# A change to a kernel

A Trainium2 kernel in raw Bass. Each change is traced through the code before it is run; then its result is given, and at the end why.

## The inputs

From the reference program:

~~~python
kernel_name = 'mk_early_fusion_d1_tok_img768_r4_b605f3'
~~~

The reference program's inputs, by name, type and shape:

~~~text
x: float32 [32, 3, 96, 96]
txt: float32 [32, 128, 192]
L0_tok_ln_gamma: float32 [3840]
L0_tok_ln_beta: float32 [3840]
L0_tok_W: float32 [192, 3840]
L0_tok_b: float32 [192]
L0_attn_w_key: float32 [512, 192]
L0_attn_w_value: float32 [512, 192]
L0_attn_w_query: float32 [512, 192]
L0_attn_w_gate: float32 [8, 192]
L0_attn_w_out: float32 [192, 512]
L0_ffn_norm_w: float32 [192]
L0_ffn_router_w: float32 [8, 192]
L0_ffn_gate_w: float32 [8, 384, 192]
L0_ffn_up_w: float32 [8, 384, 192]
L0_ffn_down_w: float32 [8, 192, 384]
~~~

## The kernel

This version passes the check below. Parts that the changes do not touch are left out, as marked.

~~~python
import itertools
from contextlib import ExitStack
import concourse.bass as bass
from concourse import mybir
ALU = mybir.AluOpType
ACT = mybir.ActivationFunctionType
AX = mybir.AxisListType
F32 = mybir.dt.float32
F32R = mybir.dt.float32r
BF16 = mybir.dt.bfloat16
I32 = mybir.dt.int32
U32 = mybir.dt.uint32
P = 128
B = 32
D = 192
DH = 96
GRID = 6
NPATCH = GRID * GRID
CH = 3
PARTS = 5
PFEAT = 16 * 16 * PARTS * CH
SEQ = 164
TQ = 4
TILES = SEQ // TQ
PTILES = NPATCH // TQ
CHUNK = 16
HEAD_S = 3 * CHUNK
CT_TILES = CHUNK // TQ
CHUNKS = -(-SEQ // CHUNK)
NH = 8
DK = 64
SPAD = CHUNKS * CHUNK
NE = 8
DE = 384
FC = DE // P
REGION = TILES * P + P
SLOTS = TILES * 2 + NE - 1
TAB = SLOTS + 2
D1 = P
D2 = D - P
LN_EPS = 1e-5
RMS_EPS = 1e-6
DECAY = 0.95
WRITE = 0.1
C_KEY, C_TOK = 0, CHUNKS
C_MASK = C_TOK + TILES
C_EXP = C_MASK + CHUNK
C_SLOT = C_EXP + NE
C_DEST = C_SLOT + TAB
C_PAD = C_DEST + TILES
C_EPS = C_PAD + 2
C_SEL = C_EPS + 2
C_PICK = C_SEL + TQ
C_ALL = C_PICK + CHUNK
WCOLS = 30
WPIECE = (0, 6, 15, 24, 30)
Q_GATE, Q_NORM, Q_GB = 0, 2 * P, 2 * P + 2
Q_STAT = Q_GB + 2 * WCOLS
Q_ALL = Q_STAT + 24
EARLY = (0, 1, 2, 5, 6)
LATE = (3, 4, 7, 8)
DROW = D + 3
TOKENS = B * SEQ
GROUP = 4
LOADS = (0, 1, 2, 4, 8, 12, 16, 20, 24, 28, 32, 36, 40, 41)
LOWER = (0, 7, 14, 21, 28, 35, 41)
LOWER_ORDER = (4, 5, 0, 1, 2, 3)
POOLED = 13
XC = D + NE
AC = XC + NE
DOWN_UNITS = 4
UNITS = DOWN_UNITS + 3 * NE
RING = 3
PATCH_BANK = (0, 1, 5, 6)
PROJ_BANK = (4, 7, 2, 3)
LN_GROUPS = (range(9, 17), range(17, 25), range(25, 33), range(33, 41), EARLY, LATE)
NORMED = tuple(t for g in LN_GROUPS for t in g)
XBUF = 3
TURNS = 2 * CHUNKS
class Steps:
    def __init__(self, eng, sem):
        self.eng, self.sem, self.base, self.n = eng, sem, 0, 0
    def mark(self, ins):
        self.n += 1
        return ins.then_inc(self.sem, 1)
    def wait(self):
        self.eng.wait_ge(self.sem, self.base + self.n)
    def wait_apart(self):
        self.wait()
        self.eng.nop(nofuse=True)
    def link(self, ins):
        self.mark(ins)
        self.wait()
def build(nc, pixels, bands, text, W, bias, attn_w, par, norm_w, router_w, gu_w, down_w, consts, out):
    with ExitStack() as ctx:
# ... lines 96 to 98 left out
        def at(name, shape, dt, offset):
            return nc.alloc_sbuf_tensor_at(name, shape, dt, offset=offset)
        def room(nbytes):
            a = top[0]
            top[0] = a + nbytes + (-nbytes) % 32
            assert top[0] <= nc.sbuf_usable_end, top[0]
            return a
        def sb(name, shape, dt=F32):
            n = 4 if dt != BF16 else 2
            for s in shape[1:]:
                n *= s
            return at(name, shape, dt, room(n))
        def sem(name):
            return ctx.enter_context(nc.semaphore(name))
# ... lines 113 to 148 left out
        xfd = [at(f"xf{p}", [P, CT_TILES, DROW], F32, r_gh + 9280 + 3136 * p) for p in range(XBUF)]
# ... lines 150 to 163 left out
        slotf = sb("slotf", [P, 3, TAB])
        tabf = sb("tabf", [P, TAB, NE])
        ct = sb("ct", [P, 8, NE])
        cti = sb("cti", [P, 2, NE], I32)
# ... lines 168 to 175 left out
        onesb = sb("onesb", [P, P], BF16)
# ... lines 177 to 202 left out
        a2 = sb("a2", [P, CHUNKS, 4])
        nst = [sb(f"nst{i}", [DH, 2, AC]) for i in range(2)]
        z = sb("z", [P, 4, NE])
        top8 = sb("top8", [P, CHUNKS * 4 * 8])
        i8 = sb("i8", [P, 4, 8], U32)
        idxf = sb("idxf", [P, TILES * 2])
        lowx = sb("lowx", [P, TILES])
        rankf = sb("rankf", [P, TILES * 2])
        r_xT0 = room(4096)
        xT = [at("xT0", [DH, 2, 512], F32, r_xT0), at("xT1", [DH, 2, 512], F32, r_gh)]
        tmp = [at(f"tmp{i}", [P, D], F32, r_xT0 + 2048 + 768 * i) for i in range(2)]
        selw = at("selw", [P, (PTILES + 2) * (NPATCH + TQ)], F32, r_xT0)
        selw3 = selw[:].rearrange("p (t s) -> p t s", s=NPATCH + TQ)[:, :, 0:TQ]
        selb = at("selb", [P, PTILES + 2, TQ], F32, r_xT0 + 4 * (PTILES + 2) * (NPATCH + TQ))
        zrow = sb("zrow", [P, DROW])
# ... lines 218 to 220 left out
        ecs = sb("ecs", [P, NE, 5], BF16)
        smask = sb("smask", [P, NE, 5], BF16)
        posu = [sb(f"posu{p}", [P, 8], U32) for p in range(XBUF)]
# ... lines 224 to 226 left out
        disp = nc.dram_tensor("disp", [(NE + 1) * REGION, DROW], F32, kind="Internal").ap()
        ydram = nc.dram_tensor("ydram", [2 * TOKENS + 4 * P, D], F32, kind="Internal").ap()
        bank = [ctx.enter_context(nc.psum_tensor(f"bank{i}", [P, 512], F32)) for i in range(5)]
        pair = ctx.enter_context(nc.psum_tensor("pair", [P, 1024], F32))
        bank += [pair[:, 0:512], pair[:, 512:1024]]
        bank.append(ctx.enter_context(nc.psum_tensor("bank7", [P, 512], F32)))
        pair4 = pair[:].rearrange("p (k w) -> p k w", k=2)[:, :, 0:2 * AC].rearrange("p k (j w) -> p k j w", j=2)
        RK = 2 * AC
# ... lines 235 to 242 left out
        s_pool = sem("pool_steps")
        s_dve, s_low = sem("dve_steps"), sem("lower_results_scaled")
# ... lines 245 to 261 left out
        s_sc, s_sm = sem("scores_mm"), sem("scores_masked")
        s_rt, s_rows = sem("rows_mm"), sem("rows_out")
        s_o, s_h2, s_z, s_nu, s_ns, s_st0 = (sem(n) for n in (
            "attn_mm", "h2_ready", "router_sums", "state_mm", "state_ready", "state_zeroed"))
        s_v2, s_sd2, s_s2, s_xf = sem("var2"), sem("std2"), sem("rstd2"), sem("xf_ready")
        s_e, s_pf, s_pos, s_upd = (sem(n) for n in ("onehots", "prefix_mm", "positions", "residual_ready"))
        s_scat = [[sem(f"scattered{p}_{j}") for j in range(4)] for p in range(XBUF)]
        s_hi, s_lo, s_cnt = sem("expert_high"), sem("expert_low"), sem("counts_ready")
        s_cread, s_tab, s_zf = sem("counts_mm"), sem("table"), sem("tail_zeroed")
        s_xs = [sem(f"xs_in{i}") for i in range(2)]
        s_ys = [sem(f"y_stored{i}") for i in range(2)]
        s_xst, s_xh, s_xlo, s_gu, s_sg, s_hh = (sem(n) for n in (
            "xsT_mm", "xsT_high", "xsT_low", "gate_up_mm", "silu", "hidden"))
        s_ht, s_hth, s_htl, s_dn, s_y = (sem(n) for n in (
# ... lines 276 to 285 left out
        def seat(h):
            return NH // 2 * (h % 2) + h // 2
        def wcol(dr):
            return WPIECE[dr + 1]
# ... lines 290 to 293 left out
            def there(k):
                return "".join(p for p, a in zip(parts, ahead) if 0 <= k + a < SLOTS)
# ... lines 296 to 302 left out
        def of_group(row, g):
            if g < 4:
                return row[:, LN_GROUPS[g][0]:LN_GROUPS[g][-1] + 1]
            if g == 4:
                return row[:, 0:7]
            names = "p (a b) q -> p a b q" if len(row.shape) == 3 else "p (a b) -> p a b"
            return row[:, 3:11].rearrange(names, b=4)[:, :, 0:2]
        def nt(c):
            return min(CT_TILES, TILES - CT_TILES * c)
        def scattered(c):
            return 32 * (c // XBUF)
        def unit(n):
            k = n - DOWN_UNITS
            return None if k < 0 else (k // 3, k % 3)
        def turn_units(t):
            return range(t * UNITS // TURNS, (t + 1) * UNITS // TURNS)
        def load_results(eng, g):
            a, b = LOADS[g], LOADS[g + 1]
            eng.dma_start(yall4[:, 1, a:b, :], y_rows[:, a:b, 1, :]).then_inc(s_yg[g], 16)
        def load_lower(eng, g):
            a, b = LOWER[g], LOWER[g + 1]
            eng.dma_start(yall4[:, 0, a:b, :], y_rows[:, a:b, 0, :]).then_inc(s_yl[g], 16)
        def store_group(eng, side, t):
            n = min(GROUP, TILES - t)
            eng.wait_ge(s_fin, t + n)
            for q in (2 * side, 2 * side + 1):
                eng.dma_start(out_q[q][:, t:t + n, :], hres3[32 * q:32 * q + 32, t:t + n, :]).then_inc(s_out[side], 16)
        head_bank = (bank[0][:, 0:4 * HEAD_S], bank[2][:, P:P + 4 * HEAD_S])
        @block.sync
        def _(sp):
            def weights_in(i):
                a, b = WPIECE[i], WPIECE[i + 1]
                sp.dma_start(wraw[:, a:b, :], W[:, a:b, :]).then_inc(s_wraw[i], 16)
            def pixels_in(i, rows, cols):
                sp.dma_start(imgT[:, rows, cols], pixels[:, rows, cols]).then_inc(s_img[i], 16)
# ... lines 338 to 366 left out
            for r in range(2 * NE):
                if r >= RING:
                    sp.wait_ge(s_lo, DOWN_UNITS + 3 * ((r - RING) // 2) + (r - RING) % 2 + 2)
                for half in range(2):
                    sp.dma_start(ring[r % RING][64 * half:64 * half + 64, :], gu_w[P:D, r // 2, r % 2]).then_inc(s_rawr[r % RING], 16)
            sp.dma_start(disp[NE * REGION:NE * REGION + P, :], zrow[:]).then_inc(s_zf, 16)
            sp.wait_ge(s_cnt, 1)
            for e in range(NE):
                n = sp.value_load(cti[0:1, 1, e:e + 1], min_val=0, max_val=TILES * P)
                sp.dma_start(disp[bass.ds(n + e * REGION, P), :], zrow[:]).then_inc(s_zf, 16)
            sp.wait_ge(s_zf, 16 * (NE + 1))
            sp.wait_ge(s_tab, 1)
            for p in range(XBUF):
                for j in range(4):
                    n = len([c for c in range(p, CHUNKS, XBUF) if 4 * c + j < TILES])
                    sp.wait_ge(s_scat[p][j], 32 * n)
            def load_slot(s, b, first=False):
                if not first:
                    sp.wait_ge(s_xst, s - 1)
                    sp.wait_ge(s_dest, s - 1)
                row = sp.value_load(tab[0:1, 0, bass.ds(s, 1)], min_val=0, max_val=NE * REGION)
                sp.dma_start(xs[b][:, 0:D], disp[bass.ds(row, P), 0:D]).then_inc(s_xs[b], 16)
                sp.dma_start(xs[b][:, D:2 * P + 3], disp[bass.ds(row, P), D1:DROW]).then_inc(s_xs[b], 16)
            load_slot(0, 0, True)
            load_slot(1, 1, True)
            with sp.Fori(0, SLOTS // 2 - 1) as i:
                for b in range(2):
                    load_slot(2 * i + 2 + b, b)
            if SLOTS % 2:
                load_slot(SLOTS - 1, 0)
            stored = [sp.value_load(cti[0:1, 0, b:b + 1], min_val=16, max_val=16 * ((SLOTS + 1) // 2)) for b in range(2)]
            for b in range(2):
                sp.wait_ge(s_ys[b], stored[b])
            for g in LOWER_ORDER:
                load_lower(sp, g)
            for b in range(2):
                sp.wait_ge(s_ys[b], 16 * ((SLOTS + 1 - b) // 2))
            for g in range(0, len(LOADS) - 1, 2):
                load_results(sp, g)
# ... lines 406 to 410 left out
        def _(act):
# ... lines 412 to 416 left out
            def square(out, src, k):
                nc.scalar.activation(out, src, ACT.Square, accum_out=sc[:, k // 12, k % 12:k % 12 + 1]).then_inc(s_sq, 1)
                act.wait_ge(s_sq, next(square_n))
            def squares(p):
                i, j = p // 3, p % 3
                lines = (0, 1) if i == 0 else (i + 1,)
                if j == 0:
                    for b in lines:
                        act.wait_ge(s_band[b], 16)
                for b in lines:
                    square(sqjunk[:], band[b % 2][:, :, :, 16 * j:16 * j + 32], 12 * j + 3 * b + 1)
                square(sqjunk[:, :, 0:8, 0:16], band[i % 2][:, :, 8:16, 16 * j + 8:16 * j + 24], 12 * j + 3 * i + 2)
                square(sqjunk[:, :, 0:8, 0:16], band[(i + 1) % 2][:, :, 0:8, 16 * j + 8:16 * j + 24], 12 * j + 3 * i + 3)
            def projection(n):
                act.wait_ge(s_k0, n + 1)
                to = (k0T, v0T)[n // 2]
                nc.scalar.copy(to[:, 2 * (n % 2):2 * (n % 2) + 2, HEAD_S:SPAD],
                               bank[PROJ_BANK[n]][:, 0:2 * (SPAD - HEAD_S)].rearrange("p (k s) -> p k s", k=2)).then_inc(s_k0out, 1)
# ... lines 435 to 444 left out
            def std_text(g):
                act.wait_ge(s_v1, g + 1)
                nc.scalar.activation(of_group(std1, g), of_group(mvt[:, :, 1], g), ACT.Sqrt,
                                     bias=cst[:, C_EPS:C_EPS + 1]).then_inc(s_sd1, 1)
            def add_norm(g, part=slice(None)):
                act.wait_ge(s_r1, g + 1)
                for t in LN_GROUPS[g][part]:
                    nc.scalar.activation(hres3[:, t, :], hres3[:, t, :], ACT.Identity, scale=a1[:, t:t + 1],
                                         bias=b1[:, t:t + 1]).then_inc(s_h1, 1)
# ... lines 454 to 478 left out
            def keys(h):
                act.wait_ge(s_kv, h + 1)
                nc.scalar.copy(keysT[:, :, 3:CHUNKS, CHUNK * seat(h):CHUNK * seat(h) + CHUNK],
                               bank[4 + h % 4][0:DH, 0:2 * (SPAD - HEAD_S)].rearrange("p (m c s) -> p m c s", m=2, s=CHUNK)
                               ).then_inc(s_kvout, 1)
# ... lines 484 to 489 left out
            act.wait_ge(s_k0, 5)
            nc.scalar.copy(k0T[:, :, 0:HEAD_S], head_bank[0].rearrange("p (k s) -> p k s", k=4)).then_inc(s_k0head, 1)
            act.wait_ge(s_pick, 2)
            add_norm(5)
# ... lines 494 to 496 left out
            def xT_out(c, half):
                act.wait_ge(s_t, 2 * c + half + 1)
                if c >= 2:
                    act.wait_ge(s_nu, c - 1)
                w = P * min(2, nt(c) - 2 * half)
                nc.scalar.copy(xT[c % 2][:, :, 256 * half:256 * half + w],
                               bank[1][0:DH, :].rearrange("p (m s) -> p m s", m=2)[:, :, 0:w]).then_inc(s_xT, 1)
# ... lines 504 to 509 left out
            def rows(c):
                act.wait_ge(s_rt, c + 1)
                if c >= 2:
                    act.wait_ge(s_nu, c - 1)
                nc.scalar.activation(crow[c % 2][:], bank[7][:, D:D + XC], ACT.Copy,
                                     scale=kgate[:, c:c + 1]).then_inc(s_rows, 1)
                nc.scalar.copy(arow[c % 2][:], bank[7][:, 0:D]).then_inc(s_rows, 1)
            def state_out(c):
                act.wait_ge(s_nu, c)
                nc.scalar.copy(nst[c % 2][:, :, 0:XC], bank[4][0:DH, 0:2 * XC].rearrange("p (m d) -> p m d", m=2)
                               ).then_inc(s_ns, 1)
            def std2(c):
                act.wait_ge(s_v2, c + 1)
                v = mv2[:, 0:nt(c), 1]
                nc.scalar.activation(sq[:, 0, 0:nt(c)], v, ACT.Sqrt, bias=cst[:, C_EPS:C_EPS + 1])
                nc.scalar.activation(sq[:, 1, 0:nt(c)], v, ACT.Sqrt, scale=1.0 + RMS_EPS,
                                     bias=cst[:, C_EPS + 1:C_EPS + 2]).then_inc(s_sd2, 1)
            def norm2(c):
                act.wait_ge(s_s2, c + 1)
                n, x = nt(c), c % XBUF
                if c >= XBUF:
                    for j in range(n):
                        act.wait_ge(s_scat[x][j], scattered(c))
                nc.scalar.copy(xfd[x][:, 0:n, D + 1:DROW],
                               cst[:, C_DEST + 4 * c:C_DEST + 4 * c + n].unsqueeze(2).to_broadcast([P, n, 2]))
                nc.scalar.copy(xfd[x][:, 0:n, D], lowx[:, 4 * c:4 * c + n])
                for j in range(n):
                    nc.scalar.activation(xfd[c % XBUF][:, j, 0:D], hres3[:, 4 * c + j, :], ACT.Identity,
                                         scale=rs[:, c, 1, j:j + 1], bias=bb[:, c, 1, j:j + 1]).then_inc(s_xf, 1)
            def add_norm2(c):
                for j in range(nt(c)):
                    t = hres3[:, 4 * c + j, :]
                    nc.scalar.activation(t, t, ACT.Identity, scale=a2[:, c, j:j + 1],
                                         bias=bb[:, c, 0, j:j + 1]).then_inc(s_upd, 1)
# ... lines 544 to 591 left out
            def step(k, b, parts="xsht"):
                if "x" in parts:
                    act.wait_ge(s_xst, k + 3)
                    nc.scalar.copy(xh[b][:], bank[5][:, 0:2 * P]).then_inc(s_xh, 1)
                if "s" in parts:
                    act.wait_ge(s_gu, k + 2)
                    nc.scalar.activation(sg[1 - b][:], bank[2 * (1 - b)][:, 0:DE], ACT.Silu).then_inc(s_sg, 1)
                if "h" in parts:
                    act.wait_ge(s_ht, k + 1)
                    nc.scalar.copy(hth[b][:], bank[4][:, 0:DE]).then_inc(s_hth, 1)
                if "t" in parts:
                    o = 1 - b
                    act.wait_ge(s_dn, k)
                    if not isinstance(k, int) or k > 2:
                        act.wait_ge(s_y, k - 2)
                    nc.scalar.copy(ylo[o][:], bank[6 + o][:, D:2 * D]).then_inc(s_ylo, 1)
            pipeline(act, step, "xsht", (2, 1, 0, -1), peel=2)
            act.wait_ge(s_wts, 1)
# ... lines 610 to 616 left out
            for b in range(2):
                act.wait_ge(s_ys[b], 16 * ((SLOTS + 1 - b) // 2))
            for g in range(1, len(LOADS) - 1, 2):
                load_results(act, g)
# ... lines 621 to 630 left out
        def _(pool):
            pool.memset(onesf[:], 1.0).then_inc(s_pool, 1)
            pool.memset(ident[:], 0.0).then_inc(s_pool, 1)
            pool.memset(onesb[:], 1.0).then_inc(s_pool, 1)
            pool.memset(ltri[:], 1.0).then_inc(s_pool, 1)
            pool.memset(selw[:], 0.0).then_inc(s_pool, 1)
            pool.wait_ge(s_pool, 5)
            pool.affine_select(out=ident[:], in_=ident[:], compare_op=ALU.not_equal, fill=1.0, base=0,
                               pattern=[[-1, P]], channel_multiplier=1)
            pool.affine_select(out=ltri[:], in_=ltri[:], compare_op=ALU.is_gt, fill=0.0, base=0,
                               pattern=[[1, P]], channel_multiplier=-1).then_inc(s_cons, 1)
            def behind_tensor(i, j):
                if i == CHUNKS:
                    return
                if j == 1:
                    pool.wait_ge(s_o, 2 * i + 1)
                elif j == 2 and nt(i) > 2:
                    pool.wait_ge(s_o, 2 * i + 2)
                elif j == 3 and i + 1 < CHUNKS:
                    pool.wait_ge(s_sc, i + 2)
            def scatter(c):
                pool.wait_ge(s_pos, c + 1)
                for j in range(nt(c)):
                    pool.wait_ge(s_xf, 4 * c + j + 1)
                    behind_tensor(c + 1, j)
                    pool.nop(nofuse=True)
                    for k in range(2):
                        pool.indirect_dma_start(disp, bass.IndirectOffsetOnAxis(
                            ap=posu[c % XBUF][:, 2 * j + k:2 * j + k + 1], axis=0), xfd[c % XBUF][:, j, :], None
                            ).then_inc(s_scat[c % XBUF][j], 16)
            for c in range(CHUNKS):
                scatter(c)
            def store(k, b):
                pool.wait_ge(s_y, k + 1)
                pool.tensor_copy(dnow[b][:], dest[:, bass.ds(k, 1)]).then_inc(s_dnow, 1)
                pool.wait_ge(s_dnow, k + 1)
                pool.nop(nofuse=True)
                pool.indirect_dma_start(ydram, bass.IndirectOffsetOnAxis(ap=dnow[b][:], axis=0),
                                        ysb[b][:], None).then_inc(s_ys[b], 16)
            with pool.Fori(0, SLOTS // 2) as i:
                for b in range(2):
                    store(2 * i + b, b)
            if SLOTS % 2:
                store(SLOTS - 1, 0)
            pool.wait_ge(s_upd, TILES)
            for n in range(TILES - POOLED, TILES):
                pool.wait_ge(s_low, n + 1 - (TILES - POOLED))
                pool.tensor_tensor(hres3[:, n, :], hres3[:, n, :], yall4[:, 0, n, :], ALU.add).then_inc(s_pool, 1)
        @block.tensor
        def _(pe):
# ... lines 681 to 705 left out
            def project(dst, w, hp, a, b):
                for m in range(2):
                    ins = pe.matmul(dst, w[:, m, P * hp:P * hp + P], x0T[:, m, a:b], start=(m == 0), stop=(m == 1))
                return ins
            def values_of(h, m, which):
                o = 64 * (h % 2)
                return ((wq, k0T), (woT, v0T))[which][0][o:o + 64, h // 2, DH * m:DH * m + DH]
            def text_kv(which, hp):
                w = SPAD - HEAD_S
                if hp >= 2:
                    pe.wait_ge((s_kvout, s_vvout)[which], 2 * hp - 2)
                elif which:
                    pe.wait_ge(s_kvout, 2 * hp + 6)
                for m in range(2):
                    for o in range(2):
                        ins = pe.matmul(bank[4 + 2 * (hp % 2) + o][0:DH, w * m:w * m + w], values_of(2 * hp + o, m, which),
                                        (k0T, v0T)[which][64 * o:64 * o + 64, hp, HEAD_S:SPAD], start=True, stop=True)
                        if m:
                            ins.then_inc(s_kv, 1)
            def head_kv(which, hp):
                for m in range(2):
                    for o in range(2):
                        ins = pe.matmul(bank[4 + 2 * which + o][0:DH, 192 * m:192 * m + 192].rearrange(
                                            "p (c f) -> p c f", c=3)[:, :, CHUNK * hp:CHUNK * hp + CHUNK],
                                        values_of(2 * hp + o, m, which), (k0T, v0T)[which][64 * o:64 * o + 64, hp, 0:HEAD_S],
                                        start=True, stop=True)
                        if m:
                            ins.then_inc(s_kv, 1)
            def turn(c, half):
                tiles = range(4 * c + 2 * half, 4 * c + min(nt(c), 2 * half + 2))
                pe.wait_ge(s_h1, 1 + max(NORMED.index(t) for t in tiles))
                if c or half:
                    pe.wait_ge(s_xT, 2 * c + half)
                for jj, t in enumerate(tiles):
                    for m in range(2):
                        ins = pe.transpose(bank[1][0:DH, 256 * m + P * jj:256 * m + P * jj + P],
                                           hres3[:, t, DH * m:DH * m + DH], ident[:])
                ins.then_inc(s_t, 1)
# ... lines 744 to 763 left out
            def pick(t):
                return pe.matmul(bank[2][0:NPATCH, 0:D], selw[:, NPATCH * t:NPATCH * t + NPATCH], hres3[:, t, :],
                                 start=(t == EARLY[0]), stop=False)
# ... lines 767 to 773 left out
            pe.matmul(bank[2][0:NPATCH, 0:D].rearrange("p (m d) -> p m d", m=2),
                      selb[:, 0:PTILES, :].rearrange("p t q -> p (t q)"),
                      onesf[:, 0:DH].unsqueeze(1).to_broadcast([P, 2, DH]), start=False, stop=True).then_inc(s_pick, 1)
            text_kv(1, 0)
            pe.wait_ge(s_prow, 1)
# ... lines 779 to 800 left out
            def rows(c):
                if c:
                    pe.wait_ge(s_rows, 2 * c)
                for k in range(4):
                    pe.transpose(bank[7][:, DH * k:DH * k + DH], (keysT, valsT)[k // 2][:, k % 2, c, :], ident[0:DH, 0:DH])
                for m in range(2):
                    ins = pe.matmul(bank[7][:, 2 * D:2 * D + NE], valsT[:, m, c, :], rwsc[:, m, :],
                                    start=(m == 0), stop=(m == 1))
                ins.then_inc(s_rt, 1)
            def scores(c):
                w = P * nt(c)
                pe.wait_ge(s_xT, 2 * c + (nt(c) + 1) // 2)
                if c:
                    pe.wait_ge(s_sm, c)
                for m in range(2):
                    ins = pe.matmul(bank[0][:, 0:w], keysT[:, m, c, :], xT[c % 2][:, m, 0:w], start=(m == 0), stop=(m == 1))
                ins.then_inc(s_sc, 1)
            def past(c, j):
                o = bank[5 + j // 2][:, AC * (j % 2):AC * (j % 2) + AC]
                for m in range(2):
                    pe.matmul(o, xT[c % 2][:, m, P * j:P * j + P], nst[c % 2][:, m, :], start=(m == 0), stop=False)
            def present(c, j):
                o = bank[5 + j // 2][:, AC * (j % 2):AC * (j % 2) + XC]
                return pe.matmul(o, sm[:, P * j:P * j + P], crow[c % 2][:], start=False, stop=True)
            def ranks(c):
                pe.wait_ge(s_e, c + 1)
                o = bank[6][:, RK:RK + NE * nt(c)]
                pe.matmul(o, ltri[:], eb[:, :, 1:1 + nt(c)], start=True, stop=False)
                pe.matmul(o, onesb[:], ecs[:, :, 0:nt(c)], start=False, stop=True).then_inc(s_pf, 1)
            def state(c):
                pe.wait_ge(s_ns, c + 1)
                for m in range(2):
                    ins = pe.matmul(bank[4][0:DH, XC * m:XC * m + XC], arow[c % 2][:, DH * m:DH * m + DH], crow[c % 2][:],
                                    start=False, stop=True, skip_group_check=True)
                ins.then_inc(s_nu, 1)
# ... lines 836 to 842 left out
            for c in range(CHUNKS):
# ... lines 844 to 848 left out
                    pe.wait_ge(s_z, c)
                if c >= 2:
                    pe.wait_ge(s_pos, c - 1)
                past(c, 0)
                if c:
                    ranks(c - 1)
                pe.wait_ge(s_sm, c + 1)
                last = present(c, 0)
                if nt(c) > 2:
                    past(c, 1)
                    last = present(c, 1)
                last.then_inc(s_o, 1)
                if c + 1 < CHUNKS and nt(c + 1) > 2:
                    turn(c + 1, 1)
                if nt(c) > 2:
# ... lines 864 to 867 left out
                    past(c, 3)
                    present(c, 3).then_inc(s_o, 1)
                if c + 1 < CHUNKS:
                    state(c)
# ... lines 872 to 878 left out
            pe.matmul(bank[6][:, RK + 64:RK + 64 + NE], onesb[:], ecs[:, :, nt(CHUNKS - 1)], start=True, stop=True
                      ).then_inc(s_cread, 1)
            pe.wait_ge(s_lo, UNITS)
            pe.wait_ge(s_tab, 1)
# ... lines 883 to 933 left out
        def _(v):
# ... lines 935 to 956 left out
            def halve(dst, a, n):
                ins = v.tensor_tensor(dst, a[:, 0:n, 0:D], a[:, n:2 * n, 0:D], ALU.add)
                st.link(ins)
# ... lines 960 to 972 left out
            v.tensor_tensor(red[0:1, 1, :], red[0:1, 1, :], biasr[:], ALU.add).then_inc(s_red, 1)
            v.memset(zrow[:], 0.0).then_inc(s_zrow, 1)
            v.wait_ge(s_rw8, 32)
            st.link(v.tensor_tensor(rw8[:], rw8[:], nw8[:], ALU.mult))
            st.link(v.tensor_reduce(rwm[:], rw8[:], AX.X, ALU.add))
            st.link(v.tensor_scalar(rwm[:], rwm[:], 1.0 / D, None, ALU.mult))
            v.tensor_scalar(rw8[:], rw8[:], rwm[:], None, ALU.subtract).then_inc(s_router, 1)
            st.mark(v.memset(eb[:], 0.0))
            st.link(v.memset(smask[:], 1.0))
# ... lines 982 to 1001 left out
            def patch_out(p):
                i, j = p // 3, p % 3
                acc = bank[PATCH_BANK[p % 4]]
                v.wait_ge(s_sq, 4 * min(p + 1, 3) + 3 * max(0, p - 2))
                st.link(v.tensor_reduce(var, sc[:, j, 3 * i + 1:3 * i + 5], AX.X, ALU.add))
                st.link(v.tensor_scalar(var, var, 1.0 / PFEAT, LN_EPS, ALU.mult, ALU.add))
# ... lines 1008 to 1027 left out
            def bn1(tiles, at):
                for t in tiles:
                    st.mark(v.bn_stats(stats[:, t - at, :], hres3[:, t, :]))
                st.wait_apart()
                for t in tiles:
                    ins = v.bn_aggr(mvt[:, t, :], stats[:, t - at, :])
                return ins
            def stats1(g):
                if g == 0:
                    v.wait_ge(s_txt, 16)
                bn1(LN_GROUPS[g], LN_GROUPS[g][0]).then_inc(s_v1, 1)
            def scale1(g):
# ... lines 1040 to 1047 left out
                else:
# ... lines 1049 to 1057 left out
                    v.tensor_tensor(of_group(selb, g), sel.to_broadcast(shape),
                                    b.unsqueeze(g - 2).to_broadcast(shape), ALU.mult).then_inc(s_rsel, 1)
                v.tensor_scalar(a, inv, 1.0, None, ALU.add).then_inc(s_r1, 1)
                st.link(v.tensor_scalar(den, std, 1.0, None, ALU.add))
                st.link(v.reciprocal(den, den))
                st.mark(v.tensor_tensor(decayed, den, tok, ALU.mult))
            for p in range(9):
# ... lines 1065 to 1091 left out
                if p == 4:
                    v.wait_ge(s_attw, 16)
                    st.link(v.tensor_reduce(wqm[:], wq, AX.X, ALU.add))
                    st.link(v.tensor_scalar(wqm[:], wqm[:], 1.0 / D, None, ALU.mult))
                    v.tensor_tensor(wq, wq, wqm[:].unsqueeze(2).to_broadcast([P, 4, D]), ALU.subtract).then_inc(s_wqc, 1)
                if p == 6:
                    v.wait_ge(s_ptok, 6)
# ... lines 1099 to 1110 left out
            def vals(h):
                v.wait_ge(s_kv, NH + h + 1)
                v.tensor_copy(valsT[:, :, 3:CHUNKS, CHUNK * seat(h):CHUNK * seat(h) + CHUNK],
                              bank[4 + h % 4][0:DH, 0:2 * (SPAD - HEAD_S)].rearrange("p (m c s) -> p m c s", m=2, s=CHUNK)
                              ).then_inc(s_vvout, 1)
# ... lines 1116 to 1139 left out
            def mask(c):
                w = P * nt(c)
                v.wait_ge(s_sc, c + 1)
                v.tensor_tensor(sm[:, 0:w].rearrange("p (t b) -> p t b", b=B),
                                bank[0][:, 0:w].rearrange("p (t b) -> p t b", b=B),
                                cst[:, C_MASK:C_MASK + TQ * nt(c)].unsqueeze(2).to_broadcast([P, TQ * nt(c), B]),
                                ALU.mult).then_inc(s_sm, 1)
            def residual(c):
                for j in range(nt(c)):
                    n = 4 * c + j
                    if j % 2 == 0:
                        v.wait_ge(s_o, 2 * c + j // 2 + 1)
                    v.scalar_tensor_tensor(out=hres3[:, n, :], in0=pair4[:, j // 2, j % 2, 0:D], scalar=aD[:, n:n + 1],
                                           in1=hres3[:, n, :], op0=ALU.mult, op1=ALU.add).then_inc(s_h2, 1)
            def sums(c):
                a, b = -(-nt(c) // 2), min(2, nt(c))
                zz = z[:, 0:nt(c), :].rearrange("p (k j) e -> p k j e", k=a)
                st.link(v.tensor_tensor(zz, pair4[:, 0:a, 0:b, D:XC],
                                        aD[:, 4 * c:4 * c + nt(c)].rearrange("p (k j) -> p k j", k=a).unsqueeze(3)
                                        .to_broadcast([P, a, b, NE]), ALU.mult))
                v.tensor_tensor(zz, pair4[:, 0:a, 0:b, XC:AC], zz, ALU.add).then_inc(s_z, 1)
            def stats_2(c):
                v.wait_ge(s_h2, 4 * c + nt(c))
                for j in range(nt(c)):
                    st.mark(v.bn_stats(stats2[:, j, :], hres3[:, 4 * c + j, :]))
                st.wait_apart()
                for j in range(nt(c)):
                    ins = v.bn_aggr(mv2[:, j, :], stats2[:, j, :])
                ins.then_inc(s_v2, 1)
            def picks(c):
# ... lines 1170 to 1177 left out
                st.wait_apart()
                for j in range(n):
                    st.mark(v.max_index(i8[:, j, :], t8[:, j, :], z[:, j, :]))
                st.wait()
                fi = idxf[:, 8 * c:8 * c + 2 * n]
                fi2 = fi.rearrange("p (j k) -> p j k", k=2)
                st.link(v.tensor_copy(fi2, i8[:, 0:n, 0:2]))
                st.mark(v.tensor_tensor(lowx[:, 4 * c:4 * c + n], fi2[:, :, 0], fi2[:, :, 1], ALU.min))
                ohv = oh[:, 0:16 * n]
                st.link(v.tensor_tensor(ohv.rearrange("p (a e) -> p a e", e=NE),
                                        cst[:, C_EXP:C_EXP + NE].unsqueeze(1).to_broadcast([P, 2 * n, NE]),
                                        fi.unsqueeze(2).to_broadcast([P, 2 * n, NE]), ALU.is_equal))
                o4 = ohv.rearrange("p (j k e) -> p j k e", k=2, e=NE)
                st.link(v.tensor_tensor(eb[:, :, 1:1 + n].rearrange("p e j -> p j e"), o4[:, :, 0, :], o4[:, :, 1, :], ALU.add))
# ... lines 1192 to 1194 left out
            def places(c):
                n, x = nt(c), c % XBUF
                v.wait_ge(s_pf, c + 1)
                fi = idxf[:, 8 * c:8 * c + 2 * n]
                rk = rankf[:, 8 * c:8 * c + 2 * n]
                st.link(v.tensor_tensor(ohm[:, 0:16 * n].rearrange("p (j k e) -> p j k e", k=2, e=NE),
                                        oh[:, 0:16 * n].rearrange("p (j k e) -> p j k e", k=2, e=NE),
                                        bank[6][:, RK:RK + NE * n].rearrange("p (e j) -> p j e", e=NE).unsqueeze(2)
                                        .to_broadcast([P, n, 2, NE]), ALU.mult))
                st.link(v.tensor_reduce(rk, ohm[:, 0:16 * n].rearrange("p (a e) -> p a e", e=NE), AX.X, ALU.add))
                if c >= XBUF:
                    for j in range(n):
                        v.wait_ge(s_scat[x][j], scattered(c))
                v.scalar_tensor_tensor(out=posu[x][:, 0:2 * n], in0=fi, scalar=float(REGION), in1=rk,
                                       op0=ALU.mult, op1=ALU.add).then_inc(s_pos, 1)
            def scale2(c):
                n = nt(c)
                v.wait_ge(s_sd2, c + 1)
                st.link(v.reciprocal(rs[:, c, :, 0:n], sq[:, :, 0:n]))
                st.mark(v.tensor_scalar(a2[:, c, 0:n], rs[:, c, 0, 0:n], 1.0, None, ALU.add))
                v.scalar_tensor_tensor(out=bb[:, c, :, 0:n], in0=mv2[:, 0:n, 0].unsqueeze(1).to_broadcast([P, 2, n]),
                                       scalar=-1.0, in1=rs[:, c, :, 0:n], op0=ALU.mult, op1=ALU.mult).then_inc(s_s2, 1)
                v.wait_ge(s_s2, c + 1)
            def low(n):
                v.wait_ge(s_hi, n + 1)
                if unit(n) is None:
                    raw = wd4[:, 6 * n:6 * n + 6, 1, :]
                    ins = v.tensor_tensor(raw, raw.bitcast(F32), wd4[:, 6 * n:6 * n + 6, 0, :].bitcast(F32), ALU.subtract)
                else:
                    e, k = unit(n)
                    if k == 0:
                        raw = wa5[:, e, 1]
                        ins = v.scalar_tensor_tensor(out=raw, in0=raw.bitcast(F32), scalar=nwab[:, 0:1],
                                                     in1=wa5[:, e, 0].bitcast(F32), op0=ALU.mult, op1=ALU.subtract)
                    else:
                        both = wa5[64:P, e, 2, k - 1, :]
                        ins = v.scalar_tensor_tensor(out=both, in0=ring[(2 * e + k - 1) % RING][64:P, :], scalar=nwab[64:P, 1:2],
                                                     in1=both.bitcast(F32), op0=ALU.mult, op1=ALU.subtract)
                ins.then_inc(s_lo, 1)
            mask(0)
            for c in range(CHUNKS):
# ... lines 1236 to 1240 left out
                picks(c)
                if c == 0:
                    mask(1)
                stats_2(c)
                if 0 < c < CHUNKS - 1:
                    mask(c + 1)
                places(c)
                if c < 2:
                    scale2(c)
                if c == 1:
                    for n in turn_units(2):
                        low(n)
                for n in turn_units(2 * c + 1):
                    low(n)
                if c > 1:
                    scale2(c)
            v.wait_ge(s_cread, 1)
            cnt, til, cum, fst, one = (ct[:, k, :] for k in range(5))
            st.mark(v.memset(one, 1.0))
            st.mark(v.tensor_scalar(cnt, bank[6][:, RK + 64:RK + 64 + NE], float(P - 1), None, ALU.add))
            v.tensor_copy(cti[:, 1, :], bank[6][:, RK + 64:RK + 64 + NE]).then_inc(s_cnt, 1)
            st.wait()
            st.link(v.tensor_copy(cti[:, 0, :], cnt))
            st.link(v.tensor_scalar(cti[:, 0, :], cti[:, 0, :], 7, None, ALU.arith_shift_right))
            st.link(v.tensor_copy(til, cti[:, 0, :]))
            st.link(v.tensor_tensor_scan(cum, one, til, 0.0, ALU.mult, ALU.add))
            for b in range(2):
# ... lines 1268 to 1277 left out
            st.link(v.tensor_tensor(slotf[:, 1, :], sl, slotf[:, 1, :], ALU.subtract))
            st.link(v.tensor_scalar(slotf[:, 2, :], slotf[:, 0, :], float(REGION // P), None, ALU.mult))
            st.link(v.tensor_tensor(slotf[:, 1, :], slotf[:, 1, :], slotf[:, 2, :], ALU.add))
            st.link(v.tensor_scalar(slotf[:, 1, :], slotf[:, 1, :], float(P), float(NE * REGION), ALU.mult, ALU.min))
            st.link(v.tensor_scalar(slotf[:, 0, :], slotf[:, 0, :], float(NE - 1), None, ALU.min))
            st.mark(v.tensor_copy(tab[:, 0, :], slotf[:, 1, :]))
            v.tensor_copy(tab[:, 1, :], slotf[:, 0, :]).then_inc(s_tab, 1)
            st.wait()
            t4 = top8[:].rearrange("p (c j e) -> p c j e", j=4, e=8)
            t3 = top8[:, 0:8 * TILES].rearrange("p (n e) -> p n e", e=8)
            st.link(v.tensor_tensor(t4, t4, rs[:, :, 1, :].unsqueeze(3).to_broadcast([P, CHUNKS, 4, 8]), ALU.mult))
            st.link(v.tensor_copy(esum[:], t3[:, :, 0]))
            v.tensor_tensor(t3, t3, esum[:].unsqueeze(2).to_broadcast([P, TILES, 8]), ALU.subtract).then_inc(s_w, 1)
            v.wait_ge(s_exp, 1)
            st.link(v.tensor_reduce(esum[:], t3, AX.X, ALU.add))
            st.link(v.reciprocal(esum[:], esum[:]))
            st.mark(v.tensor_tensor(t3[:, :, 0:2], t3[:, :, 0:2],
                                    esum[:].unsqueeze(2).to_broadcast([P, TILES, 2]), ALU.mult))
            first = idxf[:].rearrange("p (n k) -> p n k", k=2)[:, :, 0]
            st.link(v.tensor_tensor(t3[:, :, 2], first, lowx[:], ALU.is_equal))
            st.link(v.tensor_tensor(t3[:, :, 3], first, lowx[:], ALU.not_equal))
            st.mark(v.tensor_tensor(t3[:, :, 4:6], t3[:, :, 2:4], t3[:, :, 0:2], ALU.mult))
            for k in range(2):
                st.link(v.tensor_tensor(t3[:, :, 6 + k], t3[:, :, 3 - k], t3[:, :, k], ALU.mult))
            w2 = wts[:].rearrange("p (n k) -> p n k", k=2)
            st.mark(v.tensor_tensor(w2[:, :, 0], t3[:, :, 4], t3[:, :, 5], ALU.add))
            v.tensor_tensor(w2[:, :, 1], t3[:, :, 6], t3[:, :, 7], ALU.add).then_inc(s_wts, 1)
            v.wait_ge(s_wts, 1)
            def step(k, b, parts="xght"):
                if "x" in parts:
                    v.wait_ge(s_xst, k + 3)
                    v.scalar_tensor_tensor(out=dest[:, bass.ds(k + 2, 1)], in0=xs[b][:, 2 * P:2 * P + 1],
                                           scalar=slotf[:, 0, bass.ds(k + 2, 1)],
                                           in1=xs[b][:, 2 * P + 1 + b:2 * P + 2 + b],
                                           op0=ALU.not_equal, op1=ALU.add).then_inc(s_dest, 1)
                    v.wait_ge(s_xh, k + 3)
                    v.tensor_tensor(xl[b][:], bank[5][:, 0:2 * P], xh[b][:].bitcast(F32), ALU.subtract).then_inc(s_xlo, 1)
# ... lines 1315 to 1335 left out
                                                   in1=hres3[:, n, :], op0=ALU.mult, op1=ALU.add))
            st.wait()
            for g in range(len(LOADS) - 1):
                a, b = LOADS[g], LOADS[g + 1]
                v.wait_ge(s_scaled, b)
                if b > TILES - POOLED:
                    v.wait_ge(s_pool, 5 + b - (TILES - POOLED))
                v.tensor_tensor(hres3[:, a:b, :], hres3[:, a:b, :], yall4[:, 1, a:b, :], ALU.add).then_inc(s_fin, b - a)
_INS = ['x', 'txt', 'L0_tok_ln_gamma', 'L0_tok_ln_beta', 'L0_tok_W', 'L0_tok_b', 'L0_attn_w_key', 'L0_attn_w_value',
        'L0_attn_w_query', 'L0_attn_w_gate', 'L0_attn_w_out', 'L0_ffn_norm_w', 'L0_ffn_router_w', 'L0_ffn_gate_w',
        'L0_ffn_up_w', 'L0_ffn_down_w']
def shape_constants():
    import numpy as np
# ... lines 1349 to 1366 left out
def lay_out(inputs):
# ... lines 1368 to 1401 left out
    small[:, Q_NORM + 1] = np.tile(inputs["L0_ffn_norm_w"][P:], 2)
# ... lines 1403 to 1418 left out
def kernel(**inputs):
# ... lines 1420 to 1425 left out
    for name in laid:
        a = np.ascontiguousarray(laid[name])
        arrays[f"in_{name}"] = a
        args.append(nc.dram_tensor(f"in_{name}", a.shape, mybir.dt.from_np(a.dtype), kind="ExternalInput").ap())
    args.append(nc.dram_tensor("out_0", (B, SEQ, D), F32, kind="ExternalOutput").ap())
# ... lines 1431 to 1434 left out
~~~

## The check

Each version is built for the chip and then run in the instruction-level simulator with its race detector on. The run must end, and the outputs must be finite and agree with the reference within bounds. A version can fail by a data race, a semaphore race, a deadlock, NaN or inf, wrong values, a read of memory that it has not written, or a refusal by the build. The simulator fills memory that was never written with NaN and refuses most reads of bytes that still belong to an earlier tile.

## Change 1, to the kernel above

~~~diff
--- before.py
+++ after.py
@@ -77,6 +77,9 @@
 NORMED = tuple(t for g in LN_GROUPS for t in g)
 XBUF = 3
 TURNS = 2 * CHUNKS
+UPPER_LATE = range(CHUNKS - XBUF, CHUNKS)
+GUARDED = 4
+POOL_SETUP = 5
 class Steps:
     def __init__(self, eng, sem):
         self.eng, self.sem, self.base, self.n = eng, sem, 0, 0
@@ -206,7 +209,7 @@
         top8 = sb("top8", [P, CHUNKS * 4 * 8])
         i8 = sb("i8", [P, 4, 8], U32)
         idxf = sb("idxf", [P, TILES * 2])
-        lowx = sb("lowx", [P, TILES])
+        lowf = sb("lowf", [P, TILES])
         rankf = sb("rankf", [P, TILES * 2])
         r_xT0 = room(4096)
         xT = [at("xT0", [DH, 2, 512], F32, r_xT0), at("xT1", [DH, 2, 512], F32, r_gh)]
@@ -266,6 +269,7 @@
         s_v2, s_sd2, s_s2, s_xf = sem("var2"), sem("std2"), sem("rstd2"), sem("xf_ready")
         s_e, s_pf, s_pos, s_upd = (sem(n) for n in ("onehots", "prefix_mm", "positions", "residual_ready"))
         s_scat = [[sem(f"scattered{p}_{j}") for j in range(4)] for p in range(XBUF)]
+        s_upper = sem("late_uppers_scattered")
         s_hi, s_lo, s_cnt = sem("expert_high"), sem("expert_low"), sem("counts_ready")
         s_cread, s_tab, s_zf = sem("counts_mm"), sem("table"), sem("tail_zeroed")
         s_xs = [sem(f"xs_in{i}") for i in range(2)]
@@ -371,27 +375,31 @@
                     sp.dma_start(ring[r % RING][64 * half:64 * half + 64, :], gu_w[P:D, r // 2, r % 2]).then_inc(s_rawr[r % RING], 16)
             sp.dma_start(disp[NE * REGION:NE * REGION + P, :], zrow[:]).then_inc(s_zf, 16)
             sp.wait_ge(s_cnt, 1)
+            ends = [sp.value_load(cti[0:1, 1, e:e + 1], min_val=0, max_val=(TILES - 1) * P) for e in range(NE)]
             for e in range(NE):
-                n = sp.value_load(cti[0:1, 1, e:e + 1], min_val=0, max_val=TILES * P)
-                sp.dma_start(disp[bass.ds(n + e * REGION, P), :], zrow[:]).then_inc(s_zf, 16)
-            sp.wait_ge(s_zf, 16 * (NE + 1))
+                sp.dma_start(disp[bass.ds(ends[e] + e * REGION, 2 * P), :].rearrange("(k p) d -> p k d", k=2),
+                             zrow[:].unsqueeze(1).to_broadcast([P, 2, DROW])).then_inc(s_zf, 16)
             sp.wait_ge(s_tab, 1)
             for p in range(XBUF):
                 for j in range(4):
+                    late = [c for c in UPPER_LATE if c % XBUF == p and 4 * c + j < TILES]
                     n = len([c for c in range(p, CHUNKS, XBUF) if 4 * c + j < TILES])
-                    sp.wait_ge(s_scat[p][j], 32 * n)
-            def load_slot(s, b, first=False):
+                    sp.wait_ge(s_scat[p][j], 32 * n - 16 * len(late))
+            def load_slot(s, b, first=False, guarded=False):
                 if not first:
                     sp.wait_ge(s_xst, s - 1)
                     sp.wait_ge(s_dest, s - 1)
                 row = sp.value_load(tab[0:1, 0, bass.ds(s, 1)], min_val=0, max_val=NE * REGION)
+                if guarded:
+                    sp.wait_ge(s_pool, sp.value_load(cti[0:1, 1, s:s + 1], min_val=POOL_SETUP, max_val=POOL_SETUP + 1))
                 sp.dma_start(xs[b][:, 0:D], disp[bass.ds(row, P), 0:D]).then_inc(s_xs[b], 16)
                 sp.dma_start(xs[b][:, D:2 * P + 3], disp[bass.ds(row, P), D1:DROW]).then_inc(s_xs[b], 16)
-            load_slot(0, 0, True)
-            load_slot(1, 1, True)
-            with sp.Fori(0, SLOTS // 2 - 1) as i:
+            for s in range(GUARDED):
+                load_slot(s, s % 2, s < 2, True)
+            sp.wait_ge(s_pool, POOL_SETUP + 1)
+            with sp.Fori(0, (SLOTS - GUARDED) // 2) as i:
                 for b in range(2):
-                    load_slot(2 * i + 2 + b, b)
+                    load_slot(2 * i + GUARDED + b, b)
             if SLOTS % 2:
                 load_slot(SLOTS - 1, 0)
             stored = [sp.value_load(cti[0:1, 0, b:b + 1], min_val=16, max_val=16 * ((SLOTS + 1) // 2)) for b in range(2)]
@@ -532,7 +540,7 @@
                         act.wait_ge(s_scat[x][j], scattered(c))
                 nc.scalar.copy(xfd[x][:, 0:n, D + 1:DROW],
                                cst[:, C_DEST + 4 * c:C_DEST + 4 * c + n].unsqueeze(2).to_broadcast([P, n, 2]))
-                nc.scalar.copy(xfd[x][:, 0:n, D], lowx[:, 4 * c:4 * c + n])
+                nc.scalar.copy(xfd[x][:, 0:n, D], idxf[:, 8 * c:8 * c + 2 * n].rearrange("p (j k) -> p j k", k=2)[:, :, 0])
                 for j in range(n):
                     nc.scalar.activation(xfd[c % XBUF][:, j, 0:D], hres3[:, 4 * c + j, :], ACT.Identity,
                                          scale=rs[:, c, 1, j:j + 1], bias=bb[:, c, 1, j:j + 1]).then_inc(s_xf, 1)
@@ -639,27 +647,26 @@
                                pattern=[[-1, P]], channel_multiplier=1)
             pool.affine_select(out=ltri[:], in_=ltri[:], compare_op=ALU.is_gt, fill=0.0, base=0,
                                pattern=[[1, P]], channel_multiplier=-1).then_inc(s_cons, 1)
-            def behind_tensor(i, j):
-                if i == CHUNKS:
-                    return
-                if j == 1:
-                    pool.wait_ge(s_o, 2 * i + 1)
-                elif j == 2 and nt(i) > 2:
-                    pool.wait_ge(s_o, 2 * i + 2)
-                elif j == 3 and i + 1 < CHUNKS:
-                    pool.wait_ge(s_sc, i + 2)
-            def scatter(c):
+            def scatter(c, j, k, done):
+                pool.indirect_dma_start(disp, bass.IndirectOffsetOnAxis(
+                    ap=posu[c % XBUF][:, 2 * j + k:2 * j + k + 1], axis=0), xfd[c % XBUF][:, j, :], None
+                    ).then_inc(done, 16)
+            for c in range(CHUNKS):
                 pool.wait_ge(s_pos, c + 1)
+                if c == CHUNKS - 1:
+                    pool.wait_ge(s_zf, 16 * (NE + 1))
                 for j in range(nt(c)):
                     pool.wait_ge(s_xf, 4 * c + j + 1)
-                    behind_tensor(c + 1, j)
                     pool.nop(nofuse=True)
-                    for k in range(2):
-                        pool.indirect_dma_start(disp, bass.IndirectOffsetOnAxis(
-                            ap=posu[c % XBUF][:, 2 * j + k:2 * j + k + 1], axis=0), xfd[c % XBUF][:, j, :], None
-                            ).then_inc(s_scat[c % XBUF][j], 16)
-            for c in range(CHUNKS):
-                scatter(c)
+                    scatter(c, j, 0, s_scat[c % XBUF][j])
+                    if c not in UPPER_LATE:
+                        scatter(c, j, 1, s_scat[c % XBUF][j])
+            for c in UPPER_LATE:
+                for j in range(nt(c)):
+                    scatter(c, j, 1, s_upper)
+            pool.wait_ge(s_upper, 16 * sum(nt(c) for c in UPPER_LATE))
+            pool.nop(nofuse=True)
+            pool.memset(selw[:, 0:1], 0.0).then_inc(s_pool, 1)
             def store(k, b):
                 pool.wait_ge(s_y, k + 1)
                 pool.tensor_copy(dnow[b][:], dest[:, bass.ds(k, 1)]).then_inc(s_dnow, 1)
@@ -852,6 +859,9 @@
                 past(c, 0)
                 if c:
                     ranks(c - 1)
+                if c == CHUNKS - 1:
+                    pe.matmul(bank[6][:, RK + 72:RK + 72 + NE], onesb[:], ecs[:, :, nt(c - 1)], start=True, stop=True
+                              ).then_inc(s_cread, 1)
                 pe.wait_ge(s_sm, c + 1)
                 last = present(c, 0)
                 if nt(c) > 2:
@@ -1181,8 +1191,9 @@
                 st.wait()
                 fi = idxf[:, 8 * c:8 * c + 2 * n]
                 fi2 = fi.rearrange("p (j k) -> p j k", k=2)
-                st.link(v.tensor_copy(fi2, i8[:, 0:n, 0:2]))
-                st.mark(v.tensor_tensor(lowx[:, 4 * c:4 * c + n], fi2[:, :, 0], fi2[:, :, 1], ALU.min))
+                st.mark(v.tensor_tensor(fi2[:, :, 0], i8[:, 0:n, 0], i8[:, 0:n, 1], ALU.min))
+                st.mark(v.tensor_tensor(fi2[:, :, 1], i8[:, 0:n, 0], i8[:, 0:n, 1], ALU.max))
+                st.link(v.tensor_tensor(lowf[:, 4 * c:4 * c + n], i8[:, 0:n, 0], i8[:, 0:n, 1], ALU.is_lt))
                 ohv = oh[:, 0:16 * n]
                 st.link(v.tensor_tensor(ohv.rearrange("p (a e) -> p a e", e=NE),
                                         cst[:, C_EXP:C_EXP + NE].unsqueeze(1).to_broadcast([P, 2 * n, NE]),
@@ -1245,6 +1256,9 @@
                 if 0 < c < CHUNKS - 1:
                     mask(c + 1)
                 places(c)
+                if c == CHUNKS - 2:
+                    v.wait_ge(s_cread, 1)
+                    v.tensor_copy(cti[:, 1, :], bank[6][:, RK + 72:RK + 72 + NE]).then_inc(s_cnt, 1)
                 if c < 2:
                     scale2(c)
                 if c == 1:
@@ -1254,11 +1268,10 @@
                     low(n)
                 if c > 1:
                     scale2(c)
-            v.wait_ge(s_cread, 1)
+            v.wait_ge(s_cread, 2)
             cnt, til, cum, fst, one = (ct[:, k, :] for k in range(5))
             st.mark(v.memset(one, 1.0))
             st.mark(v.tensor_scalar(cnt, bank[6][:, RK + 64:RK + 64 + NE], float(P - 1), None, ALU.add))
-            v.tensor_copy(cti[:, 1, :], bank[6][:, RK + 64:RK + 64 + NE]).then_inc(s_cnt, 1)
             st.wait()
             st.link(v.tensor_copy(cti[:, 0, :], cnt))
             st.link(v.tensor_scalar(cti[:, 0, :], cti[:, 0, :], 7, None, ALU.arith_shift_right))
@@ -1281,6 +1294,8 @@
             st.link(v.tensor_scalar(slotf[:, 1, :], slotf[:, 1, :], float(P), float(NE * REGION), ALU.mult, ALU.min))
             st.link(v.tensor_scalar(slotf[:, 0, :], slotf[:, 0, :], float(NE - 1), None, ALU.min))
             st.mark(v.tensor_copy(tab[:, 0, :], slotf[:, 1, :]))
+            v.wait_ge(s_zf, 16 * (NE + 1))
+            st.mark(v.tensor_scalar(cti[:, 1, 0:GUARDED], slotf[:, 0, 0:GUARDED], 1.0, float(POOL_SETUP), ALU.min, ALU.add))
             v.tensor_copy(tab[:, 1, :], slotf[:, 0, :]).then_inc(s_tab, 1)
             st.wait()
             t4 = top8[:].rearrange("p (c j e) -> p c j e", j=4, e=8)
@@ -1293,9 +1308,8 @@
             st.link(v.reciprocal(esum[:], esum[:]))
             st.mark(v.tensor_tensor(t3[:, :, 0:2], t3[:, :, 0:2],
                                     esum[:].unsqueeze(2).to_broadcast([P, TILES, 2]), ALU.mult))
-            first = idxf[:].rearrange("p (n k) -> p n k", k=2)[:, :, 0]
-            st.link(v.tensor_tensor(t3[:, :, 2], first, lowx[:], ALU.is_equal))
-            st.link(v.tensor_tensor(t3[:, :, 3], first, lowx[:], ALU.not_equal))
+            st.mark(v.tensor_copy(t3[:, :, 2], lowf[:]))
+            st.link(v.tensor_scalar(t3[:, :, 3], lowf[:], -1.0, 1.0, ALU.mult, ALU.add))
             st.mark(v.tensor_tensor(t3[:, :, 4:6], t3[:, :, 2:4], t3[:, :, 0:2], ALU.mult))
             for k in range(2):
                 st.link(v.tensor_tensor(t3[:, :, 6 + k], t3[:, :, 3 - k], t3[:, :, k], ALU.mult))
@@ -1339,7 +1353,7 @@
                 a, b = LOADS[g], LOADS[g + 1]
                 v.wait_ge(s_scaled, b)
                 if b > TILES - POOLED:
-                    v.wait_ge(s_pool, 5 + b - (TILES - POOLED))
+                    v.wait_ge(s_pool, POOL_SETUP + 1 + b - (TILES - POOLED))
                 v.tensor_tensor(hres3[:, a:b, :], hres3[:, a:b, :], yall4[:, 1, a:b, :], ALU.add).then_inc(s_fin, b - a)
 _INS = ['x', 'txt', 'L0_tok_ln_gamma', 'L0_tok_ln_beta', 'L0_tok_W', 'L0_tok_b', 'L0_attn_w_key', 'L0_attn_w_value',
         'L0_attn_w_query', 'L0_attn_w_gate', 'L0_attn_w_out', 'L0_ffn_norm_w', 'L0_ffn_router_w', 'L0_ffn_gate_w',
~~~

### Trace

1. Hunks in order.
 - Constants `UPPER_LATE` (chunks 8, 9, 10), `GUARDED` 4, `POOL_SETUP` 5.
 - `lowx` becomes `lowf`, same shape.
 - New semaphore `s_upper`.
 - SP: tail zeroing of `disp` uses earlier counts and 256 rows; waits on `s_zf` and `s_scat` change; four unrolled slots wait on `s_pool` by register.
 - ACT `norm2`: column D comes from `idxf`.
 - Pool: `behind_tensor` removed, late upper scatters, a memset of `selw[:, 0:1]`.
 - PE: a new matmul into bank 6, columns RK+72 to RK+80, with `s_cread`.
 - DVE `picks`: min, max, is_lt. At chunk 9 a counts copy to `cti`. `s_cread` wait becomes 2. A wait on `s_zf` and a write of `cti[:, 1, 0:4]` are added. Weights use `lowf`. The `s_pool` threshold moves by 1.

2. Sizes: SEQ 164 gives TILES 41, CHUNKS 11, nt(10)=1, SLOTS 89, REGION 41*128+128 = 5376. `ends[e]` counts rows through chunk 9, at most 40*128 = 5120. Zeroing 256 rows ends at 5376 = REGION, inside the expert's region. Chunk 10 adds at most 128 rows, so the final count plus 127 stays below `ends + 256`.

3. Can the zeros overwrite real rows? Chunks 0 to 9 land below `ends`. Chunk 10 scatters only after `pool.wait_ge(s_zf, 16 * (NE + 1))`: nine DMAs, 144. Its late upper scatter comes later still. The wait closes it.

4. Does the zeroing deadlock? SP first passes ring load r=15, needing `s_lo` >= 4+3*6+0+2 = 24, so units 0 to 23. Turn 18 is range(22, 24), and turn 2c for c=9 falls in lines 1236-1240, which are left out; turn 19 starts at unit 24. If the unseen lines run even turns there, as the special case `turn_units(2)` at c=1 suggests, unit 23 precedes the chunk-9 copy. In any case, DVE at chunk 10 waits for `s_scat` of chunk 7 only, which Pool issues before its `s_zf` wait. DVE's own `s_zf` wait is after the loop. No cycle appears.

5. Scatter counts. `norm2(8)`, (9), (10) wait for 64, 64, 96, produced by chunks before 8, which still post 32 per tile. SP waits `32 * n - 16 * len(late)`: for p=1, j=0, chunks 1, 4, 7, 10 give 128-16 = 112; produced 96+16. Matches. `s_upper` totals 16*(4+4+1) = 144, and Pool waits for all 144. `posu` and `xfd` of chunks 8, 9, 10 occupy the three different buffers, with no later chunk overwriting them. `xfd` lies at `r_gh`; any expert-phase alias is in left-out lines.

6. May slots run before the late uppers? Expert 0 can only be the minimum of two distinct indices, so all its rows come from k=0. The guard value is min(expert, 1)+5: 5 for expert 0, 6 otherwise. `s_pool` reaches 5 in setup and 6 at the new memset. The `cti` write follows `v.wait_ge(s_zf, ...)`, after SP's `ends` loads, and precedes `s_tab` in the same in-order engine stream. Slots 4 on follow `wait_ge(s_pool, 6)`. The loop has (89-4)//2 = 42 trips, slots 4 to 87, then slot 88. Final pooled waits 6 + b - 28 match 13 further increments.

7. Does the Pool memset hit live data? `selw[:, 0:1]` shares bytes with `xT0[:, 0, 0]`, which chunk 10 uses. Pool has passed `s_pos` 11, which follows `s_pf` 11 and hence `ranks(10)` on PE, after `scores(10)` and `past(10, 0)`. Matmuls complete in program order, as the Trainium skill states for the TensorEngine. The printed aliases are closed.

8. Routing values. `idxf` now holds (min, max); `oh` and `places` derive from it consistently. `lowf` = (first < second) equals the old `first == lowx`, and 1-`lowf` the old complement. `st.link` after the three marked ops waits for all of them. ACT reads `idxf` after `s_s2`, which follows on DVE. Column D carries the same minimum. Values hold.

9. New matmul at PE chunk 10: after `past(10, 0)` and `ranks(9)` it writes `bank[6][:, 488:496]` (RK = 416), reading `ecs[:, :, 4]`. Picks(10) cannot overwrite `ecs` first, since DVE waits `s_cread` 1 before leaving chunk 9. The start flag clears bits in bank 6, but chunk 10 has no tiles in that bank, and `ranks(9)` is complete as a group. Its numbers are sound provided the scan in `picks` (partly left out) has the form that the final count read already needs.

10. Who reads bank 6 meanwhile? `ranks(9)` posts `s_pf` = 10 on its second matmul; the very next PE instruction is the new matmul into bank 6. DVE `places(9)` does `v.wait_ge(s_pf, c + 1)` and then reads `bank[6][:, RK:RK + NE * n]`, columns 416 to 448, all 128 partitions. No wait stands between the increment and the new matmul, and `v.wait_ge(s_cread, 1)` comes only after `places(9)`. So a TensorE write and a VectorE read share one bank and all quadrants with no order. Are disjoint columns enough? The Trainium skill states that a different address in the same bank and quadrant still collides, so columns do not separate them.

11. Is it only a matter of timing? DVE after `s_e` 10 runs `stats_2(9)` before `places(9)`, so the matmul will often be over first; `mask(10)` was issued at c=9 too. That is likelihood, not order. Elsewhere the printed kernel keeps banks apart: `s_o` is raised only after both tiles of bank 5, and `rows` waits for both copies out of bank 7. Whether the old count matmul waited for `places(10)` is in lines 872-878, left out.

12. Remaining operands: the zero DMA repeats its source with step 0, which is legal, and its destination rows are named once each. `tensor_scalar` into int32 and U32 inputs to min and max are ordinary DVE forms. Removing `behind_tensor` drops waits on `s_o` and `s_sc`; the scatter's own data are still covered by `s_pos` and `s_xf`.

13. Weighing: dataflow, counts, bounds and semaphores close. The one open place is bank 6 at chunk 10, where the unguarded matmul can coincide with the read in `places(9)`. If the detector judges order by bank, that is met first; if it judges by bytes, the version would pass. The forecast is a PSUM bank conflict, with a pass a substantial alternative.

Verdict before the run: it fails with a data race (chance of passing: 45 in 100).

### Result

The version failed with a data race.

~~~text
PsumBankConflict: PSUM bank conflict (core 0): DVE READ(pair) and the earlier PE WRITE(pair) both use PSUM bank 6, partitions 0-31, and nothing orders them: the earlier instruction is PE instruction #664 and engine DVE is only synchronized with PE instructions through #663.
Prior Instruction I-2743 :  PE Matmult out=[dt.float32@pair_set+1000:[[1024, 128], [1, 8]]] in=[dt.bfloat16@ecs_152_set+4:[[40, 128], [5, 8]], dt.bfloat16@onesb_111_set:[[128, 128], [1, 128]]] start_tensor_calc=True stop_tensor_calc=True tile_size=(128, 128) tile_position=(0, 0)  update:S[counts_mm]++1
Current Instruction I-4529 : DVE TensorTensor wait:S[prefix_mm]>=10 out=[dt.float32@ohm_150_set:[[64, 128], [1, 64]]] in=[dt.float32@oh_149_set:[[64, 128], [1, 64]], dt.float32@pair_set+928:[[1024, 128], [1, 4], [0, 2], [4, 8]]] op=AluOpType.mult  update:S[dve_steps]++1
~~~

## Trying a fix

Step 10 found it: PE #664 is the `RK + 72` matmul, writing `pair` column 1000; the DVE read from column 928 is `places(9)`, released by `prefix_mm` 10, PE #663. The matmul needs that read finished: `s_pos` 10, posted at the end of `places(9)`.

~~~diff
--- before.py
+++ after.py
@@ -861,4 +861,5 @@
                     ranks(c - 1)
                 if c == CHUNKS - 1:
+                    pe.wait_ge(s_pos, c)
                     pe.matmul(bank[6][:, RK + 72:RK + 72 + NE], onesb[:], ecs[:, :, nt(c - 1)], start=True, stop=True
                               ).then_inc(s_cread, 1)
~~~

At c = 10 the wait asks for `s_pos` 10, so the bank 6 read precedes the write. `places(9)` needs `ranks(9)`, already issued, and scatters through chunk 6; `mask(10)` needs `scores(10)`, earlier on PE. DVE waits for `s_cread` 1 only afterwards, so no cycle forms. The remaining risk is a hidden fault, chiefly an alias in left-out lines touching `xfd` or `selw` while guarded slots start early. Chance of passing: 77 in 100.

The patched version passed the check.

The patched version passed, which bears out the named cause; it was not run on a chip. The wait cures the fault by giving the write and the read a real order. It gives up an overlap: at chunk 10, PE, `present(10, 0)` included, is held until `places(9)` ends. Wait and matmul could likely stand below `last.then_inc(s_o, 1)` instead, which is untested. That `scores(10)` comes earlier on PE rests on left-out lines.

## Why change 1 failed

The deciding rule, in the message and in the Trainium skill's PSUM page, goes by bank and partitions, not by address: a TensorE write and a VectorE read of one bank and quadrant need an order even at disjoint columns.

Before the change no count matmul stood between `ranks(9)` and `ranks(10)`. The printed `pe.wait_ge(s_e, c + 1)` in `ranks(10)` likely put the next write to that bank behind `places(9)`, as the DVE lines that raise `s_e` are left out.

On a chip. The skill says that a TensorE write and a VectorE read in one bank and quadrant at once raise `PSUM_COLLISION`, with colliding reads mostly wrong, even at disjoint columns. Whether the two would overlap in time on a chip is not run.

The trace in hindsight. The forecast was right, and step 10 decided it. RK = 2 * 208 = 416, so columns 488 to 495 fit offset 1000 = 512 + 488.

One figure in step 5 is false: `norm2(9)` waits for `scattered(9)` = 32 * (9 // 3) = 96, not 64. Chunks 0, 3 and 6 still post 32 per tile each, 96 in all, so the step's conclusion stands.

The result settles the doubt of step 13: between a TensorE write and a VectorE read in PSUM, the detector judges by bank and partitions, not by bytes. Step 11's remark that the matmul "will often be over first" was a guess at timing, and the detector does not go by it.

Steps 4, 7, 9 and 11, and the last sentence of step 5, touched left-out lines. The failing run did not settle these; the patched version, which keeps those lines, ended cleanly in the simulator.

To carry over. When a matmul is added to a PSUM bank that another engine reads or writes in the same 32-partition quadrant, find the wait that orders that engine's neighbouring accesses there against this very matmul: a semaphore raised by the matmul before it does not, and disjoint columns do not help.
